# A change to a kernel

A Trainium2 kernel in raw Bass. Each change is traced through the code before it is run; then its result is given, and at the end why.

## The inputs

From the reference program:

~~~python
kernel_name = 'mk_decoder_postln_d4_seqx_r8_b44de6'
~~~

The reference program's inputs, by name, type and shape:

~~~text
x: float32 [4, 512, 128]
ctx_1024: float32 [4, 77, 128]
mask_1x1xSxS2_ik0: int32 [1, 1, 512, 77]
L0_attn_Wq: float32 [128, 128]
L0_attn_bq: float32 [128]
L0_attn_Wk: float32 [128, 128]
L0_attn_bk: float32 [128]
L0_attn_Wv: float32 [128, 128]
L0_attn_bv: float32 [128]
L0_attn_Wo: float32 [128, 128]
L0_attn_bo: float32 [128]
L0_xattn_Wk1: float32 [16, 128, 8]
L0_xattn_Wv1: float32 [16, 128, 8]
L0_xattn_Wq1: float32 [16, 128, 8]
L0_xattn_Wo1: float32 [128, 128]
L0_xattn_bo1: float32 [128]
L0_xattn_Wk2: float32 [16, 128, 8]
L0_xattn_Wv2: float32 [16, 128, 8]
L0_xattn_Wq2: float32 [16, 128, 8]
L0_xattn_Wo2: float32 [128, 128]
L0_xattn_bo2: float32 [128]
L0_xattn_Wf: float32 [128, 128]
L0_xattn_bf: float32 [128]
L0_xattn_g1: float32 [128]
L0_xattn_b1: float32 [128]
L0_xattn_g2: float32 [128]
L0_xattn_b2: float32 [128]
L0_xattn_g3: float32 [128]
L0_xattn_b3: float32 [128]
L0_ffn_w_int8: int32 [128, 128]
L0_ffn_weight_scale: float32 []
L0_ffn_bias: float32 [128]
L1_attn_Wq: float32 [128, 128]
L1_attn_bq: float32 [128]
L1_attn_Wk: float32 [128, 128]
L1_attn_bk: float32 [128]
L1_attn_Wv: float32 [128, 128]
L1_attn_bv: float32 [128]
L1_attn_Wo: float32 [128, 128]
L1_attn_bo: float32 [128]
L1_xattn_Wq: float32 [128, 128]
L1_xattn_bq: float32 [128]
L1_xattn_Wk: float32 [128, 128]
L1_xattn_bk: float32 [128]
L1_xattn_Wv: float32 [128, 128]
L1_xattn_bv: float32 [128]
L1_xattn_Wo: float32 [128, 128]
L1_xattn_bo: float32 [128]
L1_ffn_Wr: float32 [128, 8]
L1_ffn_br: float32 [8]
L1_ffn_W1: float32 [8, 128, 512]
L1_ffn_b1: float32 [8, 512]
L1_ffn_W2: float32 [8, 512, 128]
L1_ffn_b2: float32 [8, 128]
L2_attn_encoder_hidden_states: float32 [1, 256, 128]
L2_attn_scorer_logits: float32 [1, 256]
L2_attn_ln1_g: float32 [128]
L2_attn_ln1_b: float32 [128]
L2_attn_c_attn_w: float32 [128, 384]
L2_attn_c_attn_b: float32 [384]
L2_attn_attn_proj_w: float32 [128, 128]
L2_attn_attn_proj_b: float32 [128]
L2_attn_lnx_g: float32 [128]
L2_attn_lnx_b: float32 [128]
L2_attn_q_attn_w: float32 [128, 128]
L2_attn_q_attn_b: float32 [128]
L2_attn_x_kv_w: float32 [128, 256]
L2_attn_x_kv_b: float32 [256]
L2_attn_x_proj_w: float32 [128, 128]
L2_attn_x_proj_b: float32 [128]
L2_attn_ln2_g: float32 [128]
L2_attn_ln2_b: float32 [128]
L2_attn_fc_w: float32 [128, 512]
L2_attn_fc_b: float32 [512]
L2_attn_mlp_proj_w: float32 [512, 128]
L2_attn_mlp_proj_b: float32 [128]
L2_xattn_Wq: float32 [128, 128]
L2_xattn_bq: float32 [128]
L2_xattn_Wk: float32 [128, 128]
L2_xattn_bk: float32 [128]
L2_xattn_Wv: float32 [128, 128]
L2_xattn_bv: float32 [128]
L2_xattn_Wo: float32 [128, 128]
L2_xattn_bo: float32 [128]
L2_ffn_Wr: float32 [128, 16]
L2_ffn_br: float32 [16]
L2_ffn_W1: float32 [16, 128, 512]
L2_ffn_b1: float32 [16, 512]
L2_ffn_W2: float32 [16, 512, 128]
L2_ffn_b2: float32 [16, 128]
L3_attn_in_proj_weight: float32 [3072, 128]
L3_attn_in_proj_bias: float32 [3072]
L3_attn_out_proj_weight: float32 [128, 1024]
L3_attn_out_proj_bias: float32 [128]
L3_xattn_Wq: float32 [128, 128]
L3_xattn_bq: float32 [128]
L3_xattn_Wk: float32 [128, 128]
L3_xattn_bk: float32 [128]
L3_xattn_Wv: float32 [128, 128]
L3_xattn_bv: float32 [128]
L3_xattn_Wo: float32 [128, 128]
L3_xattn_bo: float32 [128]
L3_ffn_ws1: float32 [128, 128]
L3_ffn_bs1: float32 [128]
L3_ffn_ws2: float32 [128, 128]
L3_ffn_bs2: float32 [128]
L3_ffn_We1: float32 [31, 128, 128]
L3_ffn_Be1: float32 [31, 128]
L3_ffn_We2: float32 [31, 128, 128]
L3_ffn_Be2: float32 [31, 128]
L3_ffn_Wr: float32 [128, 31]
L3_ffn_br: float32 [31]
~~~

## The kernel

This version passes the check below. Parts that the changes do not touch are left out, as marked.

~~~python
from contextlib import ExitStack
import numpy as np
import concourse.bass as bass
from concourse import mybir
F32 = mybir.dt.float32
BF16 = mybir.dt.bfloat16
I32 = mybir.dt.int32
ALU = mybir.AluOpType
ACT = mybir.ActivationFunctionType
AX_X = mybir.AxisListType.X
P = 128
B, S, D = 4, 512, 128
QT = S // P
# ... lines 14 to 21 left out
HG = 4
# ... lines 23 to 50 left out
    at, out = 0, {}
# ... lines 52 to 63 left out
class Own:
    def __init__(self, eng, sem):
        self.eng, self.sem, self.n = eng, sem, 0
    def mark(self, ins):
        ins.then_inc(self.sem, 1)
        self.n += 1
    def wait(self):
        since(self.eng, self.sem, self.n)
# ... lines 72 to 115 left out
OPENS = ("q", "k", "v", "rq", "rk", "rows", "gather", "turn", "out", "back", "hidden", "logits", "ranks")
# ... lines 117 to 131 left out
class Plan:
    def __init__(self, chains, turns, routing):
        self.at = []
# ... lines 135 to 160 left out
    def light(self, job):
# ... lines 162 to 164 left out
        if job.kind in ("load", "unload"):
            self.put(t + 2.0 * u, "back", job)
# ... lines 167 to 214 left out
    def finish(self, job, t):
# ... lines 216 to 225 left out
        self.put(t + 1.0, "back", job)
# ... lines 227 to 316 left out
    def needs(self, item):
        task, x = item[0:2]
        job = x
        before = self.before.get(job)
# ... lines 321 to 423 left out
        if task == "back":
            return [] if job.kind in ("load", "unload") else [("post_c" if job.post == "tail" else "post_b", x)]
        if task == "back_evac":
            return [("back", x)]
# ... lines 428 to 536 left out
    def passes(self, item):
# ... lines 538 to 540 left out
        if task == "max":
            c, banks = x.job.att, x.job.att.max_steps[item[2]]
            bank, t = banks[item[3]], banks[0][0][0]
            if c.wide:
                half = (HG * x.g + bank[0][1]) // 8
                mask = P if c.masks == "causal" else max(2 - t, 0) * P if c.masks == "tril2" else 0
                return [(half, columns(c.keys_of[t]))] * len(bank) + [(half, columns(len(bank) * mask))] * (2 if mask else 0)
# ... lines 548 to 550 left out
        if task == "exp":
# ... lines 552 to 554 left out
            score = [(half, columns(S - c.first_q[k])) for half in halves]
# ... lines 556 to 563 left out
        return [("all", {"q": 0.9, "rq": 0.9, "rk": 0.9, "k": 0.05 + 0.85 * wide, "v": 0.1 + wide, "rows": 0.3, "gather": 0.6,
                         "turn": 0.6, "back": 0.6, "local": 2.3, "hidden": 0.9,
                         "logits": 0.8 * self.routing.span, "ranks": 0.3 * self.routing.span,
                         "out": 3.9 if task == "out" and x.kind == "mlp" else 1.2}[task])]
    def count(self):
        self.atts = [j for j in self.jobs if j.kind == "att"]
        self.before, last = {}, {}
# ... lines 571 to 576 left out
        after = self.after(items)
# ... lines 578 to 582 left out
        self.use, self.roots, rooted = {}, {}, 0
# ... lines 584 to 590 left out
        def ready(engine, item):
# ... lines 592 to 596 left out
            if item[0] == "root" and self.roots.get((item[1], item[2])) != rooted:
# ... lines 598 to 614 left out
        while any(waiting.values()):
# ... lines 616 to 646 left out
            if engine == "PE":
# ... lines 648 to 656 left out
                for where, length in self.passes(item):
                    length /= clock
                    new = "halves" if where in (0, 1) else where
                    before = max(half_free)
                    begin = max(issue, half_free[where] if new == "halves" else before)
                    if new != kind:
                        begin = max(begin, before + 0.1 / clock)
                    kind, issue, end = new, begin + 0.02, max(end, begin + length)
                    for half in (where,) if new == "halves" else (0, 1):
                        half_free[half] = begin + length
                    active += max(0.0, begin + length - max(before, begin))
                if end > at:
                    free[engine] = max(issue, max(half_free) - 0.25, (min(half_free) if kind == "halves" else end) - 0.05)
            elif engine == "SP" or task == "k_move":
                free[engine] = at + (1.3 if task == "rows_evac" and not x.job.att.wide else 0.65)
                ended["ISSUED", item] = free[engine]
                end = free[engine] + 1.8
            elif engine == "NONE":
                end = at
            else:
                end = at + self.length(engine, item)
                free[engine] = end
            ended[engine, item] = end
            closed = self.closes(item)
            if closed in bank_of and engine != "SP":
                bank_free[bank_of.pop(closed)] = (at + 0.75 if task == "post_a" else end) + 0.1
            if task in ("post_a", "quant_a"):
                self.roots[x, 1 if (x.kind == "quantized" and task == "post_a") else 0] = len(self.roots)
            if task == "post_b" and x.post == "tail":
                self.roots[x, 1] = len(self.roots)
            rooted += task == "root"
def build(nc, io):
    ctx = ExitStack()
    with ctx:
        def sb(name, shape, dt=F32):
            return ctx.enter_context(nc.sbuf_tensor(name, shape, dt))
        def ps(name, shape):
            return ctx.enter_context(nc.psum_tensor(name, shape, F32))
        pack = sb("pack", [P, PACK_W])
        rows = sb("rows", [3, ROW_W], BF16)
        def col(name, a=0, b=None):
            at, width = PACK_AT[name]
            return pack[:, at + a:at + (width if b is None else b)]
        def row(name):
            at, width = ROW_AT[name]
            return rows[:, at:at + width]
        ident = col("ident")
        ones = sb("ones", [3, P], BF16)
        ident_bf = sb("ident_bf", [P, 2, P], BF16)
        masks_bf = sb("masks_bf", [P, 2, 6 * P], BF16)
        ctx_mask_q = sb("ctx_mask_q", [P, QT * SC], BF16)
        ctx_mask_k = sb("ctx_mask_k", [P, S], BF16)
        zeros_bf = sb("zeros_bf", [3, S], BF16)
        w_q8 = sb("w_q8", [P, D])
        earlier_bf = sb("earlier_bf", [P, 2, P], BF16)
# ... lines 712 to 718 stand in the diff
        hres = sb("hres", [P, B, QT, D])
        ctxT = sb("ctxT", [P, B, SC])
        xT_flat = xT[:].rearrange("p u n -> p (u n)")
        xT_tiles = xT_flat.rearrange("p (c u n) -> p c u n", c=QT, u=B)
        xT_groups = xT_flat.rearrange("p (r u m) -> p r u m", u=B, m=32)
        q_stack = sb("q_stack", [P, Q_SLOTS, H // 2, S], BF16)
        k_stack = sb("k_stack", [P, K_SLOTS, H // 2, S], BF16)
        kc_stack = sb("kc_stack", [P, C_SLOTS, H // 2, SC], BF16)
        work = sb("work", [P, 4, S])
        q_full, k_full, q_tmp, k_tmp = (work[:, n, :] for n in range(4))
        q_parts = sb("q_parts", [P, 3, S], BF16)
        k_parts = sb("k_parts", [P, 3, S], BF16)
        values = sb("values", [P, K_SLOTS, QT, H, 32])
        c_values = sb("c_values", [P, C_SLOTS, 1, H, 32])
        o_raw = sb("o_raw", [P, S])
        probs = sb("probs", [P, 2, HG, S])
        maxima = sb("maxima", [P, 2, QT, H])
        max_parts = sb("max_parts", [P, 2, QT, 2 * H], BF16)
        max_rows = sb("max_rows", [2 * H, 2, S], BF16)
        recip = sb("recip", [P, QT * HG])
        ot = sb("ot", [P, QT, D])
        oT = sb("oT", [P, S])
        stats = sb("stats", [P, QT, 6])
        mean_var = sb("mean_var", [P, B, QT, 2])
        roots = sb("roots", [P, B, QT])
        half = sb("half", [P, QT])
        pool_t = sb("pool_t", [P, 2, QT])
        peak = sb("peak", [P, B, 2, QT])
        rstd = sb("rstd", [P, QT])
        var_eps = sb("var_eps", [P, QT])
        newton = sb("newton", [P, QT])
        logits = sb("logits", [P, QT, 32])
        rprobs = sb("rprobs", [P, QT, 32])
        picks_f = sb("picks_f", [P, K2, QT, E2])
        gates = sb("gates", [P, B, QT, 32])
        e_b2 = sb("e_b2", [32, 3, D])
        staged = sb("staged", [P, 2 * QT * RW])
        routing = sb("routing", [P, 320])
        ring = values[:].rearrange("p k t h e -> p (k t h e)")
        spare = k_stack[:].rearrange("p s h n -> p (s h n)").bitcast(F32)
        in_w = spare[:, 0:3 * LP]
        out_w = spare[:, 3 * LP:4 * LP].rearrange("p (j d) -> p j d", d=D)
        sum_heads = q_parts[:].rearrange("p a n -> p (a n)").bitcast(F32)[:, 0:8 * 32]
        outT3 = q_parts[:].rearrange("p a n -> p (a n)").bitcast(F32)[:, 8 * 32:8 * 32 + S]
        same_token = k_parts[:].rearrange("p a n -> p (a n)").bitcast(F32)[:, 0:32]
        hid = sb("hid", [P, FT1, S])
        psM = ps("psM", [P, 4, 512])
        psE = ps("psE", [P, 2, 512])
        psA = ps("psA", [P, 512])
        psB = ps("psB", [P, 512])
        loads = ctx.enter_context(nc.semaphore("loads"))
        pack_loaded = ctx.enter_context(nc.semaphore("pack_loaded"))
# ... lines 771 to 787 left out
        with Stage(nc, "cast", "zeroed", "halves_cast", "rolled", "row_parts", "own") as (
                block, cast, zeroed, halves_cast, rolled, row_parts, own):
            mask_q_i = work[:, 0, 0:QT * SC].bitcast(I32)
            mask_k_i = work[0:SC, 1, :].bitcast(I32)
            w_q8_i = work[:, 2, 0:D].bitcast(I32)
            mask_f = hres[:].rearrange("p u t d -> p (u t d)")[:, 0:6 * P]
            per = ROW_W // P
            row_f = work[:, 3, 0:per]
            row_high, row_mid, row_low = (work[:, 3, a:a + per // 2].bitcast(BF16) for a in (64, 128, 192))
            @block.sync
            def _(sp):
# ... lines 799 to 806 left out
                for b in range(B):
                    sp.dma_start(xt[:, b], io["x"].rearrange("b (t p) d -> p b t d", p=P)[:, b]).then_inc(loads, 16)
# ... lines 809 to 819 left out
            def _(pool):
# ... lines 821 to 830 left out
                nc.gpsimd.memset(half[:], -0.5)
# ... lines 832 to 844 left out
            def _(dve):
                me = Own(dve, own)
# ... lines 847 to 860 left out
                me.mark(nc.vector.tensor_tensor(row_f, row_f, row_high, ALU.subtract))
# ... lines 862 to 864 left out
                me.mark(nc.vector.tensor_tensor(row_low, row_f, row_mid, ALU.subtract))
                me.wait()
                dve.sem_inc(row_parts, 1)
        def inverse_root(me, y, v, t=None):
            n = v.shape[1]
            me.mark(nc.vector.tensor_scalar(y.bitcast(I32), v.bitcast(I32), -0.5, 1597463007.0, ALU.mult, ALU.add))
            me.wait()
            for _ in range(4):
                t = newton[:, 0:n] if t is None else t
                me.mark(nc.vector.scalar_tensor_tensor(out=t, in0=y, scalar=-0.5, in1=y, op0=ALU.mult, op1=ALU.mult))
                me.wait()
                me.mark(nc.vector.tensor_tensor(t, t, v, ALU.mult))
                me.wait()
                me.mark(nc.vector.scalar_tensor_tensor(out=y, in0=t, scalar=1.5, in1=y, op0=ALU.add, op1=ALU.mult))
                me.wait()
        def layer_norm(me, out, src, eps):
# ... lines 881 to 885 left out
            for t in range(n):
                me.mark(nc.vector.bn_aggr(mean_var[:, 0, t, :], stats[:, t, :]))
            me.wait()
            me.mark(nc.vector.tensor_scalar(var_eps[:, 0:n], mean_var[:, 0, 0:n, 1], eps, None, ALU.add))
            me.wait()
            inverse_root(me, rstd[:, 0:n], var_eps[:, 0:n])
            for t in range(n):
                me.mark(nc.vector.tensor_scalar(out[:, t, :], src[:, t, :], mean_var[:, 0, t, 0:1], rstd[:, t:t + 1],
                                                ALU.subtract, ALU.mult))
# ... lines 895 to 925 left out
        def parts(me, engine, src, tmp, out, n):
            me.mark(engine.tensor_copy(out[:, 0, 0:n], src[:, 0:n]))
            me.wait()
            me.mark(engine.tensor_tensor(tmp[:, 0:n], src[:, 0:n], out[:, 0, 0:n], ALU.subtract))
# ... lines 930 to 932 left out
            return engine.tensor_tensor(out[:, 2, 0:n], tmp[:, 0:n], out[:, 1, 0:n], ALU.subtract)
        class Routing:
            def __init__(self, li, n_exp, top, span, late):
# ... lines 936 to 962 left out
                if late:
                    hres_f = hres[:].rearrange("p u t d -> p (u t d)")
# ... lines 965 to 986 left out
            def stage_rows(self, me, k, u, j):
# ... lines 988 to 990 left out
                me.mark(nc.gpsimd.tensor_copy(to[:, :, 0:D], xt[:, u]))
# ... lines 992 to 1060 left out
            def place(self, me, k0, src, free):
# ... lines 1062 to 1069 left out
                me.mark(nc.vector.tensor_tensor(self.short, self.short, self.before, ALU.subtract))
                me.mark(nc.vector.tensor_tensor(self.before, self.before, counted, ALU.add))
                me.wait()
                me.mark(nc.vector.tensor_tensor(rank, src[:, 0:self.G * n].rearrange("p (t e) -> p t e", e=n),
                                                self.every(self.short), ALU.subtract))
                me.mark(nc.vector.tensor_scalar(self.gap, self.before, P / 2 - 0.5, 1.0 / P, ALU.add, ALU.mult))
                me.wait()
                me.eng.sem_inc(free, 1)
# ... lines 1078 to 1081 left out
                me.mark(nc.vector.tensor_tensor(self.new, self.gap, self.tiles, ALU.subtract))
                me.mark(nc.vector.tensor_tensor(inside(a), self.gap, self.tiles, ALU.subtract))
# ... lines 1084 to 1095 left out
                me.mark(nc.vector.tensor_tensor(self.begin, self.end, self.new, ALU.subtract))
# ... lines 1097 to 1100 left out
                if k0:
                    me.mark(nc.vector.tensor_tensor(self.gap, self.open_row, self.begin, ALU.subtract))
# ... lines 1103 to 1120 left out
            def list_pages(self, me, last):
# ... lines 1122 to 1134 left out
                else:
                    me.mark(nc.vector.scalar_tensor_tensor(out=self.gap, in0=self.end, scalar=float(P), in1=self.open_row,
                                                           op0=ALU.mult, op1=ALU.subtract))
# ... lines 1138 to 1155 left out
        def segment(plan, weights, meanwhile=None, rest_needed=False):
# ... lines 1157 to 1209 left out
            with Stage(nc, "max_scored", "max_taken", "exp_scored", "exp_taken", "pv_done", "x_full0", "x_full1",
# ... lines 1211 to 1270 left out
                def _(pe):
# ... lines 1272 to 1303 left out
                    for item in plan.order["PE"]:
# ... lines 1305 to 1399 left out
                        elif task == "q":
                            if plan.before[job]:
                                wait_freed(pe, plan.before[job], "back")
# ... lines 1403 to 1405 left out
                        elif task == "k":
                            if job.att.own_keys:
                                wait_freed(pe, plan.before[job], "back")
# ... lines 1409 to 1411 left out
                        elif task == "v":
                            c = job.att
                            if c.own_keys:
                                wait_freed(pe, plan.before[job], "back")
# ... lines 1416 to 1469 left out
                        elif task == "hidden":
                            f = item[2]
                            wait_freed(pe, plan.before[job], "back")
                            out, full = bank_x(job, "hidden", f)
                            nc.tensor.matmul(out[:, :], col("fc", f * P, (f + 1) * P), xT[:, job.u, :], start=True,
# ... lines 1475 to 1486 left out
                        elif task == "out":
                            if job.kind == "linear":
                                wait_freed(pe, plan.before[job], "back")
# ... lines 1490 to 1494 left out
                            else:
                                w, bias = weights[job.kind]
                                tokens_out(pe, out, xT[:, job.u], w, bias).then_inc(full, 1)
                        elif task == "logits":
                            n, G = routing.n, routing.G
                            for j in job.part:
                                wait_freed(pe, plan.before[j], "back")
# ... lines 1502 to 1505 left out
                            for g in range(G):
                                u, t = job.part[g // QT].u, g % QT
                                tokens = xT_tiles[:, t, u] if routing.late else xT[:, u, t * P:(t + 1) * P]
# ... lines 1509 to 1515 left out
                        elif task == "back":
                            if job.kind not in ("load", "unload"):
                                pe.wait_ge(turn_ready, turned_no[job])
                            out, full = bank_x(job, "back")
                            src = xT[:, job.u].rearrange("p (t n) -> p t n", n=P) if job.kind == "unload" else job.dest
                            turn(pe, out, src).then_inc(full, 1)
                @block.scalar
                def _(act):
                    for item in plan.order["ACT"]:
# ... lines 1525 to 1577 left out
                        elif task == "turn_evac" and job.kind == "quantized":
                            src, free = wait_full(act, job, "turn")
                            nc.scalar.copy(xT[:, job.u, :], src[:, :]).then_inc(free, 1)
# ... lines 1581 to 1585 left out
                        elif task == "gelu":
# ... lines 1587 to 1594 left out
                            act.sem_inc(gelu_done, 1)
                        elif task == "back_evac":
                            src, free = wait_full(act, job, "back")
                            if job.kind == "unload":
                                nc.scalar.copy(flat(xt[:, job.u]), src[:, :]).then_inc(free, 1)
                            elif job.affine:
                                g, b = (col(v) for v in job.affine)
                                nc.scalar.activation(xT[:, job.u, :], src[:, :], ACT.Identity, bias=b, scale=g)\
                                    .then_inc(free, 1)
                            else:
                                x_to = job.att.q(job.u) if job.att and job.att.q is x_tile_unit else xT[:, job.u, :]
                                nc.scalar.copy(x_to, src[:, :]).then_inc(free, 1)
                @block.vector
                def _(dve):
                    me = Own(dve, own_dve)
                    def measure(job, part, src):
                        n = plan.roots[job, part]
# ... lines 1612 to 1615 left out
                        for t in range(QT):
                            last = nc.vector.bn_aggr(mean_var[:, job.u, t, :], stats[:, t, :])
                        last.then_inc(stats_done, 1)
                    def normalise(job, part, out, src):
                        u = job.u
                        dve.wait_ge(root_done, plan.roots[job, part] + 1)
                        for t in range(QT):
                            me.mark(nc.vector.tensor_scalar(out[:, t, :], src[:, t, :], mean_var[:, u, t, 0:1],
                                                            roots[:, u, t:t + 1], ALU.subtract, ALU.mult))
                        me.wait()
# ... lines 1626 to 1634 left out
                    for item in plan.order["DVE"]:
# ... lines 1636 to 1691 left out
                        elif task == "split":
# ... lines 1693 to 1703 left out
                            nc.vector.tensor_tensor(low, top, high, ALU.subtract).then_inc(max_split, 1)
# ... lines 1705 to 1729 left out
                        elif task == "quant_a":
                            u = job.u
                            n = plan.roots[job, 0]
                            me.mark(nc.vector.tensor_tensor(flat(hres[:, u]), flat(xt[:, u]), flat(xt[:, u]), ALU.mult))
                            me.wait()
                            me.mark(nc.vector.tensor_reduce(peak[:, u, 0, :], hres[:, u], AX_X, ALU.add))
                            me.wait()
                            since(dve, stats_done, n)
                            nc.vector.tensor_scalar(mean_var[:, u, :, 1], peak[:, u, 0, :], 1.0 / D, None, ALU.mult)\
                                .then_inc(stats_done, 1)
                        elif task == "quant_b":
                            u = job.u
                            dve.wait_ge(root_done, plan.roots[job, 0] + 1)
                            quant_scale(me, u)
                        elif task == "quant_c":
                            quant_round(me, job.u)
                            dve.sem_inc(quant_ready, 1)
                        elif task == "post_a" and job.post == "norm":
                            measure(job, 0, xt[:, job.u])
                        elif task == "post_a":
# ... lines 1750 to 1752 left out
                            to = hres if job.post in ("inner", "inner2", "mlp") else yt
                            if job.post in ("std", "inner"):
                                nc.vector.tensor_tensor(flat(to[:, u]), src[:, :], flat(xt[:, u]), ALU.add).then_inc(free, 1)
                            elif job.post == "relu":
                                nc.vector.scalar_tensor_tensor(out=flat(yt[:, u]), in0=src[:, :], scalar=0.0,
                                                               in1=flat(xt[:, u]), op0=ALU.max, op1=ALU.add).then_inc(free, 1)
# ... lines 1759 to 1764 left out
                            else:
                                nc.vector.tensor_tensor(flat(hres[:, u]), src[:, :], flat(hres[:, u]), ALU.add)\
                                    .then_inc(free, 1)
                            wait_freed(dve, job, "out")
                            if job.post == "mlp":
                                me.mark(nc.vector.tensor_tensor(flat(yt[:, u]), flat(hres[:, u]), flat(xt[:, u]), ALU.add))
# ... lines 1771 to 1773 left out
                        elif task == "post_b":
                            u = job.u
                            part = 1 if job.kind == "quantized" else 0
                            src = {"norm": xt, "inner": hres, "inner2": hres}.get(job.post, yt)
                            to = xt if job.post in ("std", "mlp") else yt
                            normalise(job, part, to[:, u], src[:, u])
                            if job.post == "twice":
                                gain_shift(yt[:, u], "g2", "b2")
                            if job.post == "tail":
                                gain_shift(yt[:, u], "g3", "b3")
                                me.mark(nc.vector.tensor_tensor(flat(yt[:, u]), flat(yt[:, u]), flat(xt[:, u]), ALU.add))
                                me.wait()
                                measure(job, 1, yt[:, u])
                            else:
                                dve.sem_inc(turn_ready, 1)
                        elif task == "pick_a":
# ... lines 1790 to 1796 left out
                            me.mark(nc.vector.tensor_tensor(routing.grid(routing.lg), src, routing.each(routing.peak),
                                                            ALU.subtract))
                            me.wait()
                            dve.sem_inc(free, 1)
                            dve.sem_inc(route_shifted, 1)
                        elif task == "pick_b":
# ... lines 1803 to 1805 left out
                            dve.sem_inc(route_picked, 1)
                        elif task == "slots":
                            src, free = wait_full(dve, job, "ranks")
                            routing.place(me, route_at[job.part[0]], src, free)
                            dve.sem_inc(route_placed, 1)
# ... lines 1811 to 1813 left out
                        elif task == "post_c":
                            normalise(job, 1, xt[:, job.u], yt[:, job.u])
                            dve.sem_inc(turn_ready, 1)
                @block.gpsimd
                def _(pool):
                    me = Own(pool, own_pool)
                    q_before = k_before = None
                    for item in plan.order["POOL"]:
# ... lines 1822 to 1852 left out
                        elif task == "label":
# ... lines 1854 to 1856 left out
                            pool.sem_inc(route_labelled, 1)
# ... lines 1858 to 1862 left out
                        elif task == "root":
                            part = item[2]
                            u, n = job.u, plan.roots[job, part]
                            eps = 1e-6 if job.post in ("relu", "twice", "tail") and part == 0 or (
                                job.kind == "quantized" and part == 0) else 1e-5
                            v, t, y = pool_t[:, 0, :], pool_t[:, 1, :], roots[:, u, :]
# ... lines 1869 to 1871 left out
                            me.mark(nc.gpsimd.tensor_scalar(v, mean_var[:, u, :, 1], eps, None, ALU.add))
                            me.wait()
                            me.mark(nc.gpsimd.tensor_tensor(y, v, half[:], ALU.pow))
# ... lines 1875 to 1906 left out
        def quant_scale(me, u):
            q, y = hres[:, u], yt[:, u]
            b, a = peak[:, u, 0, :], peak[:, u, 1, :]
            for t in range(QT):
                me.mark(nc.vector.tensor_scalar(y[:, t, :], xt[:, u, t, :], roots[:, u, t:t + 1], None, ALU.mult))
# ... lines 1912 to 1915 left out
            me.mark(nc.vector.tensor_reduce(b, q, AX_X, ALU.max))
            me.wait()
            me.mark(nc.vector.tensor_scalar(b, b, 1e-5, None, ALU.max))
            me.wait()
            me.mark(nc.vector.reciprocal(b, b))
            me.wait()
            me.mark(nc.vector.tensor_scalar(b, b, 127.0, None, ALU.mult))
            me.wait()
            me.mark(nc.vector.reciprocal(a, b))
            me.wait()
        def quant_round(me, u):
            q, y = hres[:, u], yt[:, u]
            for t in range(QT):
                me.mark(nc.vector.tensor_scalar(q[:, t, :], y[:, t, :], peak[:, u, 0, t:t + 1], 12582912.0,
                                                ALU.mult, ALU.add))
            me.wait()
            me.mark(nc.vector.tensor_scalar(flat(q), flat(q), -12582912.0, 127.0, ALU.add, ALU.min))
            me.wait()
            me.mark(nc.vector.tensor_scalar(flat(q), flat(q), -128.0, None, ALU.max))
            me.wait()
            for t in range(QT):
                me.mark(nc.vector.scalar_tensor_tensor(out=q[:, t, :], in0=q[:, t, :], scalar=peak[:, u, 1, t:t + 1],
                                                       in1=y[:, t, :], op0=ALU.mult, op1=ALU.subtract))
            me.wait()
            me.mark(nc.vector.tensor_tensor(flat(y), flat(y), flat(q), ALU.add))
            me.wait()
        def routed_experts(routing, weights, ft=FT1, ahead=None, shared=False, grouped=False):
            li, n_exp, top = routing.li, routing.n, routing.top
            NT = pages(n_exp, top)
            WIDE = 2 * ft * P + ft
            W_SLOTS, X_SLOTS, Y_SLOTS, AHEAD = 5, 12, 5, 5
            func = ACT.Gelu if shared else ACT.Relu
            act_f = range(0, (ft + 1) // 2)
            dve_f = range((ft + 1) // 2, ft)
            sorted_x, (placed, *y_sent) = sorted_rows[li - 1], scatters[li - 1]
            by_token = nc.dram_tensor(f"by_token{li}", ((1 + top) * B * S, D), F32, kind="Internal").ap()
            def words(tile, a, *shape):
                n = int(np.prod(shape))
                names = " ".join("abc"[0:len(shape)])
                sizes = {k: v for k, v in zip("abc", shape)}
                return tile[:, a:a + n].rearrange(f"p ({names}) -> p {names}", **sizes)
            probs_f = probs[:].rearrange("p a h s -> p (a h s)")
            hid_f, work_f = (t[:].rearrange("p a s -> p (a s)") for t in (hid, work))
            flat_q = q_stack[:].rearrange("p s h n -> p (s h n)").bitcast(F32)
            late = 2 * WIDE
            if shared:
                *w_slot, w_shared = (flat_q[:, WIDE * n:WIDE * (n + 1)] for n in range(W_SLOTS + 1))
                gatesT = work[0:32]
            else:
                w_slot = [hid_f[:, 0:WIDE], work_f[:, 0:WIDE], ring[:, late:late + WIDE], ring[:, 0:WIDE],
                          ring[:, WIDE:2 * WIDE]]
                gatesT = words(flat_q, 0, B, S)[0:32] if grouped else xT[0:32]
            hidden = words(probs_f, 0, 2, ft, P)
# ... lines 1969 to 1976 stand in the diff
            biased_at = {i + 3: u for i, u in turned_at.items()}
            summed_at = {i + 4: u for i, u in turned_at.items()}
            with Stage(nc, "g_full", "g_taken", "b_full", "b_taken", "w_loaded0", "w_loaded1", "w_loaded2", "w_loaded3",
                       "w_loaded4", "x_loaded0", "x_loaded1", "x_loaded2", "x_loaded3", "x_loaded4",
                       "x_loaded5", "x_loaded6", "x_loaded7", "x_loaded8", "x_loaded9", "x_loaded10", "x_loaded11",
# ... lines 1982 to 1995 stand in the diff
                y_back = [y_back0, y_back1, y_back2, y_back3]
                def wait_loaded(eng, sems, i):
                    eng.wait_ge(sems[i % len(sems)], 16 * (i // len(sems) + 1))
                @block.sync
                def _(sp):
                    for i in range(NT):
                        e = sp.value_load(routing.owner_i[i:i + 1, 0:1], min_val=0, max_val=n_exp - 1)
                        since(sp, down, i - W_SLOTS + 1)
                        if i == 2:
                            sp.wait_ge(placed, 16 * B * QT * top)
                        sp.dma_start(w_slot[i % W_SLOTS], io[weights][bass.ds(e, 1)].rearrange("o p w -> p (o w)"))\
                            .then_inc(w_loaded[i % W_SLOTS], 16)
                        if shared and i == W_SLOTS - 1:
                            sp.dma_start(w_shared, io[weights][n_exp]).then_inc(s_loaded, 16)
                    if shared:
                        sp.wait_ge(b_taken, B)
                    for i in range(NT - Y_SLOTS, NT):
                        wait_loaded(sp, y_sent, i)
                    for u in range(B):
                        for j in range(top):
                            first = (1 + j) * B * S + u * S
                            sp.dma_start(back[u][j], by_token[first:first + S, :].rearrange("(t p) d -> p t d", p=P))\
                                .then_inc(y_back[u], 16)
                    if shared:
                        for u in range(B):
                            sp.wait_ge(x_done, u + 1)
                            sp.dma_start(io["out"].rearrange("b (t p) d -> p b t d", p=P)[:, u], xt[:, u])\
                                .then_inc(stored, 16)
                        sp.wait_ge(stored, 16 * B)
                @block.tensor
                def _(pe):
                    b_bank = [psM[:, 3, :], psM[:, 3, :]] if shared else [psE[:, 0, :], psE[:, 1, :]]
                    g_bank = [psM[:, 3 if shared else u, :] for u in range(B)]
                    def turn_gates(u):
                        if shared:
                            since(pe, b_taken, u)
                        for t in range(QT):
                            last = nc.tensor.transpose(g_bank[u][0:gated, t * P:(t + 1) * P], gates[:, u, t, 0:gated], ident)
                        last.then_inc(g_full, 1)
                    def shared_up(u):
                        pe.wait_ge(s_loaded, 16)
                        since(pe, s_taken, u)
                        nc.tensor.matmul(psM[:, 1, :], w_shared[:, 0:P], x_tile_unit(u), start=True, stop=True)\
                            .then_inc(s_full, 1)
                    def add_bias(u):
                        pe.wait_ge(g_taken, u + 1)
                        if shared:
                            pe.wait_ge(s_taken, u + 1)
                        since(pe, b_taken, u - 1)
                        for t in range(QT):
                            tokens = slice(t * P, (t + 1) * P)
                            last = nc.tensor.matmul(b_bank[u % 2][:, tokens], gatesT[0:gated, u, tokens],
# ... lines 2048 to 2100 left out
                    for u in range(0 if shared else B):
                        pe.wait_ge(x_done, u + 1)
                        since(pe, x_free, u - 1)
                        turn(pe, psE[:, u % 2, :], xt[:, u]).then_inc(x_full, 1)
                @block.scalar
                def _(act):
# ... lines 2107 to 2131 left out
                            last = nc.scalar.activation(hidden[:, i % 2, f, :], psM[:, 2 * (i % 2), f * P:(f + 1) * P],
                                                        func, bias=w_slot[i % W_SLOTS][:, 2 * ft * P + f:2 * ft * P + f + 1])
                        last.then_inc(act_h, 1)
                        if i - 1 in turned_at:
                            gates_turned(turned_at[i - 1])
                        if i - 1 in shared_at:
                            u = shared_at[i - 1]
                            act.wait_ge(s_full, u + 1)
                            nc.scalar.activation(hid[:, u, :], psM[:, 1, :], func, bias=w_shared[:, 2 * P:2 * P + 1])\
                                .then_inc(s_taken, 1)
                    for u in range(0 if shared else B):
                        gates_turned(u)
                    for u in range(0 if shared else B):
                        act.wait_ge(x_full, u + 1)
                        if grouped:
                            nc.scalar.copy(xT_groups[:, :, u, :], psE[:, u % 2, :].rearrange("p (r m) -> p r m", m=32))\
                                .then_inc(x_free, 1)
                        else:
                            nc.scalar.copy(xT[:, u, :], psE[:, u % 2, :]).then_inc(x_free, 1)
                @block.vector
                def _(dve):
                    me = Own(dve, own)
                    def sum_bias(u):
                        dve.wait_ge(b_full, u + 1)
                        nc.vector.scalar_tensor_tensor(out=flat(yt[:, u]), in0=flat(xt[:, u]), scalar=2.0 if shared else 1.0,
                                                       in1=psM[:, 3, :] if shared else psE[:, u % 2, :],
                                                       op0=ALU.mult, op1=ALU.add).then_inc(b_taken, 1)
                    def finished(i):
                        dve.wait_ge(down, i + 1)
                        if i >= Y_SLOTS:
                            wait_loaded(dve, y_sent, i - Y_SLOTS)
                        me.mark(nc.vector.tensor_scalar(y_slot[:, i % Y_SLOTS, :],
                                                        x_in[:, i % X_SLOTS, D + 1:D + 2].bitcast(I32),
                                                        col("ids", i % (B * QT), i % (B * QT) + 1), None, ALU.max))
                        me.wait()
                        nc.vector.tensor_scalar(y_out[:, i % Y_SLOTS], (psA, psB)[i % 2][:, 0:D],
                                                x_in[:, i % X_SLOTS, D:D + 1], None, ALU.mult).then_inc(y_ready, 1)
                    for i in range(NT):
                        if dve_f:
                            dve.wait_ge(uv_full, i + 1)
                            since(dve, down, i - 1)
                        for f in dve_f:
                            last = nc.vector.tensor_scalar(hidden[:, i % 2, f, :],
                                                           psM[:, 2 * (i % 2) + 1, (f - 2) * P:(f - 1) * P],
                                                           w_slot[i % W_SLOTS][:, 2 * ft * P + f:2 * ft * P + f + 1], 0.0,
                                                           ALU.add, ALU.max)
                            if f == dve_f[-1]:
                                last.then_inc(dve_h, 1)
                        if i >= 1:
                            finished(i - 1)
                        if i in summed_at:
                            sum_bias(summed_at[i])
                    finished(NT - 1)
# ... lines 2185 to 2190 stand in the diff
                        me.wait()
                        for j in range(1, top):
                            me.mark(nc.vector.tensor_tensor(hres[:, u], hres[:, u], back[u][j], ALU.add))
                            me.wait()
                        for t in range(QT):
                            me.mark(nc.vector.bn_stats(stats[:, t, :], hres[:, u, t, :]))
                        me.wait()
# ... lines 2198 to 2216 stand in the diff
                        routing.scatter(B - routing.span, i)
                    for i in range(NT):
                        pool.wait_ge(y_ready, i + 1)
# ... lines 2220 to 2225 stand in the diff
            nc.scalar.dma_start(sum_heads, io["sum_heads"]).then_inc(loads3, 16)
            nc.scalar.dma_start(same_token, io["same_token"]).then_inc(loads3, 16)
        def x_tile_unit(u):
            return xT_tiles[:, :, u, :]
        def group_order():
            order = []
            def put(*item):
                order.append(item)
            def pair(n):
                return divmod(n, 8)
            last = 8 * QT
            for b in range(-13, last + 6):
                f = b + 10
                if b % 8 == 7 and 0 <= b + 1 < last:
                    put("turn_p", (b + 1) // 8)
                if 0 <= b < last:
                    put("expand", *pair(b))
                if b % 8 == 6 and 0 <= b + 2 < last:
                    put("shift", (b + 2) // 8)
                    put("exp", (b + 2) // 8)
                if 0 <= f + 1 < last:
                    put("product", *pair(f + 1))
                if 0 <= b - 1 < last:
                    put("value", *pair(b - 1))
                    put("lift", *pair(b - 1))
                if 0 <= f + 3 < last:
                    put("q", *pair(f + 3))
                    put("k", *pair(f + 3))
                if 0 <= b + 4 < last:
                    put("v", *pair(b + 4))
                if 0 <= b - 3 < last:
                    put("out", *pair(b - 3))
                if 0 <= f < last:
                    put("score", *pair(f))
                if b % 8 == 6 and 0 <= b + 2 < last:
                    put("share", (b + 2) // 8)
                if b >= 10 and b % 8 in (2, 3, 4, 5):
                    put(("outT", "turn", "norm", "back")[b % 8 - 2], b // 8 - 1)
            return order
        def group_attention():
            order = group_order()
            banks, used = {}, [0, 0]
            for item in order:
                if item[0] in ("q", "k", "v", "turn", "back"):
                    b = len(banks) % 2
                    banks[item] = (b, used[b])
                    used[b] += 1
            flat_q = q_stack[:].rearrange("p s h n -> p (s h n)").bitcast(F32)
            q3 = flat_q[:, 0:4096].rearrange("p (j s n) -> p j s n", j=8, s=B)
            p3 = flat_q[:, 4096:5120].rearrange("p (r n) -> p r n", r=2)
            k3 = ring[:, 0:4096].rearrange("p (j s n) -> p j s n", j=8, s=B)
            v3 = probs[:].rearrange("p a h s -> p (a h s)").rearrange("p (g f) -> p g f", g=4)
            products = [work[:].rearrange("p a (t n) -> p a t n", t=B), hid[:].rearrange("p a (t n) -> p a t n", t=B)]
            own_keys = [half_of[:].rearrange("p s t d -> p (s t d)")[:, a:a + 1024] for half_of in (yt, hres) for a in (0, 1024)]
# ... lines 2280 to 2283 left out
            with Stage(nc, "e_full0", "e_full1", "e_free0", "e_free1", "multiplied", "scored", "shifted", "exped",
                       "shared", "turned_p", "expanded", "valued", "lifted", "projected", "out_taken", "normed", "own") as (
                           block, e_full0, e_full1, e_free0, e_free1, multiplied, scored, shifted, exped,
                           shared, turned_p, expanded, valued, lifted, projected, out_taken, normed, own):
# ... lines 2288 to 2296 left out
                def _(pe):
# ... lines 2298 to 2302 left out
                    for item in order:
# ... lines 2304 to 2354 left out
                        elif task == "back":
                            pe.wait_ge(normed, c + 1)
                            out, full = bank_e(*item)
                            turn(pe, out, xt[:, :, c, :]).then_inc(full, 1)
                @block.scalar
                def _(act):
                    for item in order:
# ... lines 2362 to 2389 left out
                        elif task == "back":
# ... lines 2391 to 2394 left out
                def _(dve):
                    me = Own(dve, own)
                    for item in order:
# ... lines 2398 to 2406 left out
                        elif task == "shift":
# ... lines 2408 to 2414 left out
                            nc.vector.tensor_tensor(by_key, scores.rearrange("p t (g m) -> p t g m", g=G3),
                                                    peak3.rearrange("p (g m) -> p g m", g=G3).unsqueeze(1)
                                                    .to_broadcast([P, B, G3, M3]), ALU.subtract).then_inc(shifted, 1)
# ... lines 2418 to 2438 left out
                        elif task == "norm":
                            src, free = wait_full(dve, "turn", c)
                            tokens = xt[:, :, c, :]
# ... lines 2442 to 2445 left out
                            dve.sem_inc(normed, 1)
# ... lines 2447 to 2451 left out
        x_unit = lambda u: xT[:, u, :]
# ... lines 2453 to 2465 left out
        segment(Plan([[
            Job("load", u, dest=xt[:, u]),
            Job("att", u, L0a, "std", xt[:, u], ahead=u == 0),
            Job("att", u, L0s, "relu", yt[:, u], ("g1", "b1")),
            Job("att", u, L0c, "twice", yt[:, u]),
            Job("linear", u, post="tail", dest=xt[:, u]),
            Job("quantized", u, post="std", dest=xt[:, u]),
            Job("att", u, L1a, "std", xt[:, u], ahead=u == 0),
            Job("att", u, L1c, "std", xt[:, u]),
# ... lines 2475 to 2477 left out
        segment(Plan([[
# ... lines 2479 to 2481 left out
            Job("mlp", u, post="mlp", dest=xt[:, u]),
            Job("att", u, L2x, "std", xt[:, u]),
            Job("route", u),
        ] for u in range(B)], [0, 1, 2, 3, 0, 1, 2, 3, 1, 0, 2, 3], to2), linear)
        routed_experts(to2, "experts2", ahead=load_group_weights, grouped=True)
        group_attention()
        segment(Plan([[
            Job("att", u, L3c, "std", xt[:, u], ahead=True),
# ... lines 2490 to 2609 left out
~~~

## The check

Each version is built for the chip and then run in the instruction-level simulator with its race detector on. The run must end, and the outputs must be finite and agree with the reference within bounds. A version can fail by a data race, a semaphore race, a deadlock, NaN or inf, wrong values, a read of memory that it has not written, or a refusal by the build. The simulator fills memory that was never written with NaN and refuses most reads of bytes that still belong to an earlier tile.

## Change 1, to the kernel above

~~~diff
--- before.py
+++ after.py
@@ -712,7 +712,6 @@
         picked_bf = sb("picked_bf", [P, (B * QT + 1) * E2], BF16)
         slot_i = sb("slot_i", [P, K3, B * QT], I32)
         y_slot = sb("y_slot", [P, 5, 1], I32)
-        picked_var = sb("picked_var", [P, 3, B * QT])
         xt = sb("xt", [P, B, QT, D])
         xT = sb("xT", [P, B, S])
         yt = sb("yt", [P, B, QT, D])
@@ -1969,8 +1968,8 @@
             x_turned = words(probs_f, 2 * ft * P, 2, P)
             y_out = words(probs_f, 2 * ft * P + 2 * P, Y_SLOTS, D)
             x_in = words(probs_f, 2 * ft * P + 2 * P + Y_SLOTS * D, X_SLOTS, RW)
-            back = [[hres[:, u], xT[:, u].rearrange("p (t d) -> p t d", d=D),
-                     work[:, u].rearrange("p (t d) -> p t d", d=D)][0:top] for u in range(B)]
+            others = (work, xT) if grouped else (xT, work)
+            back = [[hres[:, u], *(at[:, u].rearrange("p (t d) -> p t d", d=D) for at in others)][0:top] for u in range(B)]
             gated = n_exp + shared
             turned_at = {4 + 8 * u: u for u in range(B if shared else 0)}
             shared_at = {i + 1: u for i, u in turned_at.items()}
@@ -1982,14 +1981,14 @@
                        "t_full", "t_taken", "ua_full", "uv_full",
                        "act_h", "dve_h", "down", "y_ready", "y_back0", "y_back1",
                        "y_back2", "y_back3", "x_done", "x_full", "x_free", "s_loaded", "s_full", "s_taken", "stored",
-                       "own") as (
+                       "measured", "rooted", "own", "own_pool4") as (
                            block, g_full, g_taken, b_full, b_taken, w_loaded0, w_loaded1, w_loaded2, w_loaded3,
                            w_loaded4, x_loaded0, x_loaded1, x_loaded2, x_loaded3, x_loaded4,
                            x_loaded5, x_loaded6, x_loaded7, x_loaded8, x_loaded9, x_loaded10, x_loaded11,
                            t_full, t_taken, ua_full, uv_full,
                            act_h, dve_h, down, y_ready, y_back0, y_back1,
                            y_back2, y_back3, x_done, x_full, x_free, s_loaded, s_full, s_taken, stored,
-                           own):
+                           measured, rooted, own, own_pool4):
                 w_loaded = [w_loaded0, w_loaded1, w_loaded2, w_loaded3, w_loaded4]
                 x_loaded = [x_loaded0, x_loaded1, x_loaded2, x_loaded3, x_loaded4, x_loaded5, x_loaded6,
                             x_loaded7, x_loaded8, x_loaded9, x_loaded10, x_loaded11]
@@ -2185,6 +2184,13 @@
                     for u in range(0 if shared else B):
                         sum_bias(u)
                     dve.wait_ge(b_taken, B)
+                    def normalise(u):
+                        dve.wait_ge(rooted, u + 1)
+                        for t in range(QT):
+                            me.mark(nc.vector.tensor_scalar(xt[:, u, t, :], hres[:, u, t, :], mean_var[:, u, t, 0:1],
+                                                            roots[:, u, t:t + 1], ALU.subtract, ALU.mult))
+                        me.wait()
+                        dve.sem_inc(x_done, 1)
                     for u in range(B):
                         dve.wait_ge(y_back[u], 16 * top)
                         me.mark(nc.vector.tensor_tensor(flat(hres[:, u]), flat(hres[:, u]), flat(yt[:, u]), ALU.add))
@@ -2198,19 +2204,10 @@
                         for t in range(QT):
                             me.mark(nc.vector.bn_aggr(mean_var[:, u, t, :], stats[:, t, :]))
                         me.wait()
-                    variance = picked_var[:, 0, :]
-                    inverse = picked_var[:, 1, :]
-                    me.mark(nc.vector.tensor_scalar(variance, mean_var[:].rearrange("p u t m -> p (u t) m")[:, :, 1], 1e-5,
-                                                    None, ALU.add))
-                    me.wait()
-                    inverse_root(me, inverse, variance, picked_var[:, 2, :])
-                    for u in range(B):
-                        for t in range(QT):
-                            g = u * QT + t
-                            me.mark(nc.vector.tensor_scalar(xt[:, u, t, :], hres[:, u, t, :], mean_var[:, u, t, 0:1],
-                                                            inverse[:, g:g + 1], ALU.subtract, ALU.mult))
-                        me.wait()
-                        dve.sem_inc(x_done, 1)
+                        dve.sem_inc(measured, 1)
+                        if u:
+                            normalise(u - 1)
+                    normalise(B - 1)
                 @block.gpsimd
                 def _(pool):
                     for i in range(routing.G * top):
@@ -2220,6 +2217,24 @@
                         nc.gpsimd.indirect_dma_start(
                             by_token, bass.IndirectOffsetOnAxis(ap=y_slot[:, i % Y_SLOTS, :], axis=0),
                             y_out[:, i % Y_SLOTS], None).then_inc(y_sent[i % Y_SLOTS], 16)
+                    me = Own(pool, own_pool4)
+                    for u in range(B):
+                        v, t, y = pool_t[:, 0, :], pool_t[:, 1, :], roots[:, u, :]
+                        pool.wait_ge(measured, u + 1)
+                        me.wait()
+                        me.mark(nc.gpsimd.tensor_scalar(v, mean_var[:, u, :, 1], 1e-5, None, ALU.add))
+                        me.wait()
+                        me.mark(nc.gpsimd.tensor_tensor(y, v, half[:], ALU.pow))
+                        me.wait()
+                        me.mark(nc.gpsimd.tensor_tensor(t, y, y, ALU.mult))
+                        me.wait()
+                        me.mark(nc.gpsimd.tensor_tensor(t, t, v, ALU.mult))
+                        me.wait()
+                        me.mark(nc.gpsimd.tensor_scalar(t, t, -0.5, 1.5, ALU.mult, ALU.add))
+                        me.wait()
+                        me.mark(nc.gpsimd.tensor_tensor(y, y, t, ALU.mult))
+                        me.wait()
+                        pool.sem_inc(rooted, 1)
         def load_group_weights():
             nc.scalar.dma_start(in_w, io["in_w"]).then_inc(loads3, 16)
             nc.scalar.dma_start(out_w, io["out_w"]).then_inc(loads3, 16)
~~~

### Trace

1. The diff in order.
 - Allocation: `picked_var` ([P, 3, 16] fp32, 192 bytes per partition) goes.
 - `back`: `hres[:, u]` stays first. For `grouped` the next buffer is `work[:, u]`, then `xT[:, u]`. Otherwise it is `xT`, then `work`, cut by `[0:top]`.
 - Stage: semaphores `measured`, `rooted` and `own_pool4` are added. Names and targets are listed in the same order.
 - DVE: a local `normalise(u)` waits `rooted`, writes `xt[:, u]` and raises `x_done`.
 - DVE: the batched variance, `inverse_root` and normalise loops go. Each `u` now raises `measured`, and `normalise(u - 1)` follows for u >= 1, with `normalise(3)` last.
 - Pool: after the scatters it computes `roots[:, u, :]` from `mean_var[:, u, :, 1]`, using `pool_t` and `half`.

2. Shapes and names. `work[:, u]` and `xT[:, u]` are both [P, 512], and 512 = 4 x 128, so the rearrange gives [P, 4, 128], like `hres[:, u]`. The starred generator sees both `others` and `u`. Printed uses of `picked_var` are all removed; unprinted lines cannot be checked. `pool_t` is [P, 2, QT], `roots` is [P, B, QT] and `half` is [P, QT], so `v`, `t`, `y` and `half[:]` are all [P, 4]. `half` is filled with -0.5 by the opening `nc.gpsimd.memset(half[:], -0.5)`. The ALU.pow form is exactly that of the existing "root" task on the same engine. All operands are in SBUF, so the Trainium skill's rule in GPSIMD Engine Reference that Pool has no PSUM access is kept.

3. Semaphore counts, by hand.
 - u=0: DVE waits `y_back[0]` at 16 * top, sums, runs bn_stats and bn_aggr, does `me.wait()`, and `measured` becomes 1. No normalise follows.
 - Pool passes `measured` >= 1, finishes six instructions and sets `rooted` to 1.
 - u=1: DVE sets `measured` to 2, then `normalise(0)` waits `rooted` >= 1, and `x_done` becomes 1.
 - u=3: `measured` becomes 4, `normalise(2)` waits 3, and `normalise(3)` waits 4, giving `x_done` 4.
 Each semaphore has one incrementing engine. `measured` and `rooted` rise only after `me.wait()`, so each stands for completed writes.

4. Can Pool and DVE wait on each other? Pool reaches the root loop only after `y_ready` for all NT tiles. Those come from `finished(0)` to `finished(NT - 1)`, which precede DVE's new loop. SP's wait on `y_sent` needs Pool's scatters, issued before Pool's first `measured` wait. `measured` for u=0 therefore needs nothing later on Pool. For u=3, `measured` 4 is raised before DVE waits `rooted` 3, and Pool needs only 3 for that. No cycle arises.

5. Pool's own hazards. Each instruction is marked on `own_pool4` and followed by `me.wait()`. The chain v, y = pow, t = y*y, t = t*v, t = 1.5 - 0.5t, y = y*t is fully serial. At u=1, `v` is rewritten after the last reader of trip 0 was waited for. The skill's warning that Q7 cores are not ordered between instructions is met. Numerically this is pow(-0.5) plus one Newton step on var + 1e-5, the same eps as before, so the root stays accurate.

6. DVE's hazards. `stats` is shared by all u. At u=1 bn_stats rewrites it, but the bn_aggr readers of u=0 were waited for. `mean_var[:, 1]` may be written while Pool reads `mean_var[:, 0]`; the slices are disjoint. `normalise(0)` reads `roots[:, 0]` while Pool may write `roots[:, 1]`, also disjoint. It writes `xt[:, 0]`, whose reader `sum_bias(0)` is complete by `dve.wait_ge(b_taken, B)`. Its source `hres[:, 0]` was settled before bn_stats.

7. The earlier `x_done` opens a new overlap. PE turns `xt[:, 0]` into `psE[:, 0, :]` while DVE still sums later units. Does anything still use psE? In the unshared case `sum_bias` read it, and `b_taken` >= B is waited for before any `x_done`. Later trips are held by `since(pe, x_free, u - 1)`: at u=2 at least one evacuation is done, which frees bank 0. DVE's sums touch no PSUM. No bank conflict appears.

8. ACT then writes xT. Ungrouped: trip 0 writes `xT[:, 0, :]`, while `back[1..3][1]` may hold pending data in xT[:, 1..3], which are other slices. `back[0][1]` was consumed before `x_done` 1. The bias matmuls reading `gatesT = xT[0:32]` ended before `b_taken` B. That order holds.

9. Grouped: `xT_groups[:, :, 0, :]` takes 32 columns of every 128 across all 2048. With the old choice it would overwrite unread `back[2][1]` and `back[3][1]`, since `x_done` 1 now precedes those sums. With the new choice and top = 2 the list is `[hres, work]`, and xT holds no returned rows. If top were 3, `xT` would be in the list and would race. The value of K2, or of the top given to `to2`, is in left-out lines. The deliberately chosen order fits top = 2, but it does not prove it.

10. Is `work` free for the grouped rows? `w_slot[1]` is `work_f[:, 0:WIDE]`, overlapping several units. SP sends the return DMAs only after the last five `y_sent`, which follow `y_ready` and so `down` for every tile. By `down` NT the weights' PE reads are finished; the hidden activations, whose bias reads are in w_slot, feed those matmuls, though the PE waits on `act_h` and `dve_h` are unprinted. `gatesT` for grouped lives in `flat_q`, so late bias matmuls do not read `work`. `load_group_weights` fills k_stack, q_parts and k_parts views, not `work`. `products` in `group_attention` uses `work` only in the next stage, after DVE has consumed the rows.

11. Shared: `gatesT = work[0:32]` and `xT` are both possible return targets, with the order unchanged. `sp.wait_ge(b_taken, B)` precedes those DMAs. PE's `shared_up` reads of xT are finished by then, because `add_bias` waits `s_taken`. No transposes follow. The store of `xt[:, u]` waits `x_done` u + 1, and DVE next writes another unit.

12. Weighing: no fault is met in the printed lines. The riskiest access is ACT's `xT_groups[:, :, 0, :]` write while units 2 and 3 are unread. It is closed by `others = (work, xT) if grouped` provided two experts per token. The remaining doubt is that unseen top value, and the version is expected to pass.

Verdict before the run: it passes the check (chance of passing: 85 in 100).

### Result

The version passed the check. It also gave the right result on a Trainium2 chip.

## Why change 1 passed

A near version failed with a data race:

~~~text
RaceCondition: Single-core race (core 0)
WRITE(xT) without proper synchronization with prior op READ(xT) which is DVE instruction #2668, but this WRITE is only synchronized with DVE instructions through #2666.
Prior Instruction I-29528 : DVE TensorTensor wait:S[own]>=72 out=[dt.float32@hres_set+1024:[[2048, 128], [1, 512]]] in=[dt.float32@hres_set+1024:[[2048, 128], [1, 512]], dt.float32@xT_set+1024:[[2048, 128], [1, 512]]] op=AluOpType.add  update:S[own]++1
Current Instruction I-29052 : ACT TensorCopy wait:S[x_full]>=1 out=[dt.float32@xT_set:[[2048, 128], [128, 16], [1, 32]]] in=[dt.float32@psE_set:[[1024, 128], [1, 512]]]  update:S[x_free]++1
~~~

From that version to this one:

~~~diff
--- before.py
+++ after.py
@@ -1969,6 +1969,6 @@
             y_out = words(probs_f, 2 * ft * P + 2 * P, Y_SLOTS, D)
             x_in = words(probs_f, 2 * ft * P + 2 * P + Y_SLOTS * D, X_SLOTS, RW)
-            back = [[hres[:, u], xT[:, u].rearrange("p (t d) -> p t d", d=D),
-                     work[:, u].rearrange("p (t d) -> p t d", d=D)][0:top] for u in range(B)]
+            others = (work, xT) if grouped else (xT, work)
+            back = [[hres[:, u], *(at[:, u].rearrange("p (t d) -> p t d", d=D) for at in others)][0:top] for u in range(B)]
             gated = n_exp + shared
             turned_at = {4 + 8 * u: u for u in range(B if shared else 0)}
~~~

The riskiest place is the early `x_done`. `normalise(0)` now runs in the u=1 trip, so `x_done` reaches 1 while units 2 and 3 are still unsummed. PE then fills psE, and in a grouped stage ACT copies it to `xT_groups[:, :, 0, :]`, which is 32 columns of each 128 over all 2048. With returned rows in xT, that write hits `back[2][1]` and `back[3][1]`.

`others = (work, xT) if grouped` puts the second returned row block in `work`, so that copy meets no unread rows.

The near version kept `xT[:, u]` as second buffer. Its message names this pair: DVE instruction #2668, a TensorTensor add reading `xT_set+1024` (1024 elements is 2 x 512, so unit 2), and an ACT TensorCopy into `xT_set` with `[128, 16], [1, 32]` after `x_full` >= 1. ACT was ordered with DVE only through #2666, likely the end of the u=1 trip.

Before the change, the same xT buffer was protected because every sum preceded the batched root, and only then did `x_done` rise. The deciding rule comes from the code and the message: a signal covers only work done before it. The ungrouped copy writes only `xT[:, u, :]`, already summed.

The trace in hindsight. The forecast was right. Step 9 decided it: it found the strided copy over `back[2][1]` and `back[3][1]`, the near version's race, and the line that removes it. Step 8 is false where it says "`back[1..3][1]` may hold pending data": `x_done` 1 follows unit 1's sums, so only units 2 and 3 can be pending. Its conclusion survives, since trip 0 writes only `xT[:, 0, :]`.

Step 9 left the grouped top value open. The pass makes 2 likely, since a third list entry would put returned rows back in xT. Step 10 rested on unprinted PE waits and on an unprinted size in "overlapping several units"; the pass shows no race there under the checker.

To carry over. When a completion signal is moved from after a whole loop into its trips, check the full footprint of what the signalled engine writes, strided views included, against the buffers that later trips have still to read.
